# A change to a kernel

A Trainium2 kernel in raw Bass. Each change is traced through the code before it is run; then its result is given, and at the end why.

## The inputs

The reference program's inputs, by name, type and shape:

~~~text
x: float32 [4, 512, 256]
ctx_768: float32 [4, 64, 192]
L0_xattn_pre_w1: float32 [192, 256]
L0_xattn_pre_w2: float32 [256, 256]
L0_xattn_norm_w: float32 [4, 256]
L0_xattn_in_proj_w: float32 [4, 1024, 256]
L0_xattn_conv_w: float32 [4, 512, 4]
L0_xattn_conv_b: float32 [4, 512]
L0_xattn_x_proj_w: float32 [4, 48, 512]
L0_xattn_dt_proj_w: float32 [4, 512, 16]
L0_xattn_dt_proj_b: float32 [4, 512]
L0_xattn_A_log: float32 [4, 512, 16]
L0_xattn_D_param: float32 [4, 512]
L0_xattn_out_proj_w: float32 [4, 256, 512]
L0_xattn_final_norm_w: float32 [256]
L1_xattn_ln1_w: float32 [256]
L1_xattn_ln1_b: float32 [256]
L1_xattn_ln2_w: float32 [192]
L1_xattn_ln2_b: float32 [192]
L1_xattn_ln3_w: float32 [256]
L1_xattn_ln3_b: float32 [256]
L1_xattn_Wq: float32 [256, 256]
L1_xattn_Wkv: float32 [192, 512]
L1_xattn_Wproj: float32 [256, 256]
L1_xattn_bproj: float32 [256]
L1_xattn_W1: float32 [256, 1024]
L1_xattn_b1: float32 [1024]
L1_xattn_W2: float32 [1024, 256]
L1_xattn_b2: float32 [256]
~~~

## The kernel

This version passes the check below. Parts that the changes do not touch are left out, as marked.

~~~python
from contextlib import ExitStack
import concourse.bass as bass
from concourse import mybir
F32 = mybir.dt.float32
BF16 = mybir.dt.bfloat16
U32 = mybir.dt.uint32
ALU = mybir.AluOpType
ACT = mybir.ActivationFunctionType
AX_X = mybir.AxisListType.X
P = 128
B = 4
S = 512
PRE = 64
T = PRE + S
HALF = T // 2
D = 256
KD = D // P
DC = 192
KC = 2
PC = DC // KC
DI = 2 * D
ET = DI // P
NS = 16
R = D // 16
NX = R + 2 * NS
TAPS = 4
L = 4
UNITS = L * B
W = ET * T
BANK = 512
EPS = 1e-5
SMALL = 2.0 ** -6
HEADS = 16
HD = D // HEADS
GH = 8
HID = 4 * D
KH = HID // P
LN_EXP = "natural_log_exp_and_others"
SLOTS = 4
def mamba_xattn_kernel(nc, xT, ctxT, pre_w1, pre_w2, norm_w, in_w, conv_w, conv_b, x_w, dt_w, dt_b,
                       a_log, d_skip, out_w, fin_w, ln1, ln2, ln3, wq, wkv, wproj, bproj, w1, b1, w2, b2,
                       outT):
    with ExitStack() as top:
        def sb(name, shape, dt=F32, ctx=top):
            return ctx.enter_context(nc.sbuf_tensor(name, shape, dt))
        def sem(name):
            return top.enter_context(nc.semaphore(name))
        h = sb("h", [P, KD, B, T])
        ones = sb("ones", [P, P])
        ident = sb("ident", [P, P])
# ... lines 51 to 54 left out
def mamba_layers(nc, top, h, ones, ident, xT, ctxT, pre_w1, pre_w2, norm_w, in_w, conv_w, conv_b,
                 x_w, dt_w, dt_b, a_log, d_skip, out_w):
    with ExitStack() as ctx:
        def sb(name, shape, dt=F32):
            return ctx.enter_context(nc.sbuf_tensor(name, shape, dt))
        def psum(name, shape):
            return ctx.enter_context(nc.psum_tensor(name, shape, F32))
        def sem(name):
            return top.enter_context(nc.semaphore(name))
# ... lines 64 to 67 left out
        NPA = ET * TAPS + ET + ET + KD
# ... lines 69 to 73 left out
        cw = lambda et, k: par[:, et * TAPS + k:et * TAPS + k + 1]
        cb = lambda et: par[:, ET * TAPS + et:ET * TAPS + et + 1]
        dtb = lambda et: par[:, ET * TAPS + ET + et:ET * TAPS + ET + et + 1]
        nw = lambda kd: par[:, ET * TAPS + 2 * ET + kd:ET * TAPS + 2 * ET + kd + 1]
# ... lines 78 to 81 left out
        bcs = [sb(f"bcs{p}", [3 * 2 * NS, T], BF16) for p in range(2)]
        wexp = sb("wexp", [P, ET, T])
        ser = sb("ser", [P, ET, T])
        xn = wexp[:, 2:2 + KD, :]
        sq = ser[:, 0:KD, :]
        xraw = [wexp[:, 0, :], wexp[:, 1, :], ser[:, 2, :], ser[:, 3, :]]
        rest = ser[0:2 * NS, 0, :]
        rstd = sb("rstd", [P, T])
        xdbl = rstd[0:NX, :]
        eps = sb("eps", [P, 1])
        carrier = sb("carrier", [P, 1])
        pick = sb("pick", [3 * 2 * NS, 2 * NS], BF16)
        dA = [sb(f"dA{p}", [P, ET, T]) for p in range(3)]
        st = [sb(f"st{p}", [P, ET, T]) for p in range(SLOTS)]
        Bs = [sb(f"Bs{p}", [P, T]) for p in range(2)]
        Cs = [sb(f"Cs{p}", [P, T]) for p in range(SLOTS)]
        flat0 = st[0][:].rearrange("p e t -> p (e t)")
        flat1 = st[1][:].rearrange("p e t -> p (e t)")
# ... lines 100 to 119 left out
        par_cur = sem("par_cur")
# ... lines 121 to 123 left out
        rstd_ok = sem("rstd_ok")
        xn_ok = sem("xn_ok")
        xi_mm = sem("xi_mm")
        xraw_ok = sem("xraw_ok")
        conv_op = sem("conv_op")
        z_mm = sem("z_mm")
        z_copied = sem("z_copied")
        sz_ok = sem("sz_ok")
        xc_ok = sem("xc_ok")
        xp_mm = sem("xp_mm")
        xdbl_ok = sem("xdbl_ok")
        part_op = sem("part_op")
        dt_mm = sem("dt_mm")
        dtx_ok = sem("dtx_ok")
        sp_act = sem("sp_act")
        sp_op = sem("sp_op")
        ser_op = sem("ser_op")
        u_ok = sem("u_ok")
        bc_mm = sem("bc_mm")
        b_ok = sem("b_ok")
        c_ok = sem("c_ok")
        dA_ok = sem("dA_ok")
        dbu_ok = sem("dbu_ok")
        scanned = sem("scanned")
        c_mul = sem("c_mul")
        y_mm = sem("y_mm")
        y_out = sem("y_out")
        y_skip = sem("y_skip")
        gated = sem("gated")
        op_mm = sem("op_mm")
        op_out = sem("op_out")
        res_ok = sem("res_ok")
        SP_ACT, SER, PART = 6, 10, 5
        PLAN = ((0, None, (0,)), (0, "ss", (0, 1)), (2, "xi", (0, 1, 2)), (3, "xi", (3, 4)), (4, "xi", (5,)), (4, "op", (0,)),
                (5, "xi", (6,)), (5, "op", (1,)), (6, "xi", (7,)), (6, "op", (2,)), (7, "z", (0,)), (7, "op", (3,)),
                (8, "z", (1, 2, 3)), (9, "z", (4, 5)), (9, "xp", (0,)), (10, "xp", (1,)), (10, "dt", (0, 1)),
                (11, "dt", (2, 3)), (11, "z", (6,)), (12, "dt", (4, 5)), (13, "z", (7,)), (13, "dt", (6, 7)))
        FIRST = [(kind, c) for kind, n in (("ss", 2), ("xi", 2 * ET), ("z", 2 * ET), ("xp", 2), ("dt", 2 * ET))
                 for c in range(n)]
        AHEAD_BANKS = 4
        plan = [[(kind, c) if kind else None for at, kind, cs in PLAN if at == n for c in cs] for n in range(NS)]
        KINDS = {"ss": (ss_mm, ln_ms, 2), "xi": (xi_mm, xraw_ok, 2 * ET), "z": (z_mm, z_copied, 2 * ET),
                 "xp": (xp_mm, xdbl_ok, 2), "dt": (dt_mm, dtx_ok, 2 * ET), "op": (op_mm, op_out, 2 * KD)}
        DA_SLOT = [n % 3 for n in range(NS - 1)] + [1]
        DA_PREV = [max(m for m in range(-NS, n) if DA_SLOT[m % NS] == DA_SLOT[n]) for n in range(NS)]
        DECAYS = [(1,), (2, 3)] + [(n + 2,) for n in range(2, NS - 2)] + [(), (NS,)]
        CONVS = (3, 4, 6, 7)
        LAG = 2
        hs = lambda half: slice(HALF * half, HALF * half + HALF)
        def chunks(i, ahead):
            has_op = not (isinstance(i, int) and i < 1)
            return [[m if m and (has_op if m[0] == "op" else ahead) else None for m in step] for step in plan]
        def pj(i, m):
            rows = NX if m[0] == "xp" else P
            if isinstance(i, int) and i < 0:
                lo = FIRST.index(m) % AHEAD_BANKS * BANK
                return y_ps[0:rows, lo:lo + HALF]
            return pj_ps[0:rows, 0:HALF]
        def of_unit(i, m):
            return i - 1 if m[0] == "op" else i + 1
        def made(i, m):
            return KINDS[m[0]][0], KINDS[m[0]][2] * of_unit(i, m) + m[1] + 1
        def emptied(i, m):
            return KINDS[m[0]][1], KINDS[m[0]][2] * of_unit(i, m) + m[1] + 1
        def over_units(eng, unit):
            unit(0, 0, True)
            with eng.Fori(0, (UNITS - 2) // 2) as j:
                unit(2 * j + 1, 1, True)
                unit(2 * j + 2, 0, True)
            unit(UNITS - 1, (UNITS - 1) % 2, False)
        block = ctx.enter_context(nc.Block())
        @block.sync
        def _(sp):
# ... lines 197 to 200 left out
            for src, n in ((conv_w, ET * TAPS), (conv_b, ET), (dt_b, ET), (norm_w, KD)):
                sp.dma_start(par_all[:, :, o:o + n], src.rearrange("p (l e) -> p l e", l=L)).then_inc(par_in, 16)
                o += n
            sp.dma_start(h[:, 0, :, PRE:T], xT[0:P].rearrange("p (b t) -> p b t", b=B)).then_inc(x_in, 16)
            sp.dma_start(h[:, 1, :, PRE:T], xT[P:D].rearrange("p (b t) -> p b t", b=B)).then_inc(x_in, 16)
            def load_a(l):
                sp.dma_start(w_in[:], in_w[l].rearrange("(k p) e -> p k e", p=P)).then_inc(wA_in, 16)
                sp.dma_start(w_x[:], x_w[l].rearrange("(k p) e -> p k e", p=P)).then_inc(wA_in, 16)
                sp.dma_start(w_dt[2 * NS:NX, :], dt_w[l]).then_inc(wA_in, 16)
            def load_o(l):
                sp.dma_start(w_out[:], out_w[l].rearrange("(k p) e -> p k e", p=P)).then_inc(wO_in, 16)
# ... lines 212 to 222 left out
        def _(pool):
            nc.gpsimd.memset(ident[:], 0.0).then_inc(consts, 1)
            nc.gpsimd.memset(pick[:], 0.0).then_inc(consts, 1)
            pool.wait_ge(consts, 2)
            nc.gpsimd.affine_select(out=ident[:], in_=ident[:], compare_op=ALU.not_equal, fill=1.0, base=0,
                                    pattern=[[-1, P]], channel_multiplier=1).then_inc(consts, 1)
            for q in range(3):
                part = pick[2 * NS * q:2 * NS * (q + 1), :]
                pool.wait_ge(consts, 3 + q)
                nc.gpsimd.affine_select(out=part, in_=part, compare_op=ALU.not_equal, fill=1.0, base=0,
                                        pattern=[[-1, 2 * NS]], channel_multiplier=1).then_inc(consts, 1)
            def gate(m, p):
                pool.wait_ge(y_skip, m + 1)
                pool.wait_ge(sz_ok, m + 1)
                nc.gpsimd.tensor_tensor(xc[p][:], dt[p][:], sz[p][:], ALU.mult).then_inc(gated, 1)
            def residual(m, p):
                pool.wait_ge(op_out, 2 * KD * (m + 1))
                t = h[:, :, m % B, :]
                nc.gpsimd.tensor_tensor(t, t, dt[p][:, 0:KD, :], ALU.add).then_inc(res_ok, 1)
            def scaled_input(k, p, g):
                e = slice(2 * g, 2 * g + 2)
                pool.wait_ge(sp_op, 2 * k + g + 1)
                nc.gpsimd.tensor_tensor(u[p][:, e, :], dt[p][:, e, :], xc[p][:, e, :],
                                        ALU.mult).then_inc(u_ok, 1)
            def unit(i, p, ahead):
                q = 1 - p
                before = not (isinstance(i, int) and i == 0)
                for n in range(NS):
                    s = n % SLOTS
                    if ahead and n in (14, 15):
                        scaled_input(i + 1, q, n - 14)
                    pool.wait_ge(c_ok, NS * i + n + 1)
                    pool.wait_ge(scanned, NS * i + n + 1)
                    nc.gpsimd.tensor_tensor(st[s][:], st[s][:], Cs[s][:].unsqueeze(1).broadcast_to([P, ET, T]),
                                            ALU.mult).then_inc(c_mul, 1)
                    if before and n == 3:
                        gate(i - 1, q)
                    if before and n == 9:
                        residual(i - 1, q)
            scaled_input(0, 0, 0)
            scaled_input(0, 0, 1)
            over_units(pool, unit)
            last = UNITS - 1
            gate(last, last % 2)
            residual(last, last % 2)
        @block.tensor
        def _(pe):
            def chunk(i, q, m, before):
# ... lines 271 to 279 left out
                elif kind in ("xi", "z"):
                    if m == ("xi", 0):
                        pe.wait_ge(xn_ok, i + 2)
                        pe.wait_ge(wA_in, 48 * ((i + 1) // B + 1))
                    col = (et + (ET if kind == "z" else 0)) * P
# ... lines 285 to 289 left out
                elif kind == "dt":
                    if c == 0:
                        pe.wait_ge(xdbl_ok, 2 * (i + 2))
                    pairs = [(w_dt[2 * NS:NX, et * P:et * P + P], xdbl[2 * NS:NX, hs(half)])]
                elif kind == "op":
# ... lines 295 to 300 left out
                mm.then_inc(KINDS[kind][0], 1)
            def with_before(i, ahead):
                before = (i - 1, ("dt", 2 * ET - 1))
                out = []
                for step in chunks(i, ahead):
                    out.append([])
                    for m in step:
                        out[-1].append(m and (m, before))
                        before = (i, m) if m else before
                return out
            def spread(i, p, n, which):
                if which == 0:
                    if n == 0:
                        pe.wait_ge(part_op, PART * (i + 1))
                    if not (isinstance(i, int) and i == 0 and n == 0):
                        pe.wait_ge(c_ok, NS * i + n)
                else:
                    pe.wait_ge(b_ok, NS * i + n + 1)
                row = which * NS + n
                for half in range(2):
                    mm = nc.tensor.matmul(bc_ps[:, half, 0:HALF], pick[:, row:row + 1].broadcast_to([96, P]),
                                          bcs[p][:, hs(half)], start=True, stop=True)
                mm.then_inc(bc_mm, 1)
            def state_sum(i, n, cs):
                if n == 0 and 0 in cs:
                    if not (isinstance(i, int) and i == 0):
                        pe.wait_ge(y_out, i)
                if 0 in cs:
                    pe.wait_ge(c_mul, NS * i + n + 1)
                s = st[n % SLOTS][:].rearrange("p e t -> p (e t)")
                for c in cs:
                    lo, hi = c * BANK, min(W, (c + 1) * BANK)
                    mm = nc.tensor.matmul(y_ps[:, lo:hi], ident[:], s[:, lo:hi], start=n == 0, stop=n == NS - 1)
                if 4 in cs:
                    mm.then_inc(y_mm, 1)
            def unit(i, p, ahead):
                q = 1 - p
                steps = with_before(i, ahead)
                for n in range(NS):
                    todo = [(lambda m=m: chunk(i, q, *m)) if m else (lambda: None) for m in steps[n]]
                    todo += [lambda: None] * (3 - len(todo))
                    go = n < NS - 1 or ahead
                    nxt = (i, p, n + 1) if n < NS - 1 else (i + 1, q, 0)
                    old = (i, n - LAG) if n >= LAG else (i - 1, n - LAG + NS)
                    have = n >= LAG or not (isinstance(i, int) and i == 0)
                    todo[0]()
                    if go:
                        spread(*nxt, 1)
                    if have:
                        state_sum(*old, (0, 1, 2))
                    todo[1]()
                    if have:
                        state_sum(*old, (3, 4))
                    if n < NS - 2 or ahead:
                        spread(*((i, p, n + 2) if n < NS - 2 else (i + 1, q, n + 2 - NS)), 0)
                    todo[2]()
# ... lines 357 to 383 left out
        def _(act):
            def take_chunk(i, q, m):
                kind, c = m
                half, et = c % 2, c // 2
                k = i + 1
                src = pj(i, m)
                func, bias = ACT.Copy, 0.0
                act.wait_ge(*made(i, m))
                if kind == "ss":
                    if c == 0 and not (isinstance(k, int) and k == 0):
                        act.wait_ge(xn_ok, k)
                    dst, func, bias = rstd[:, hs(half)], ACT.Ln, eps[:, 0:1]
                elif kind == "xi":
                    dst = xraw[et][:, hs(half)]
                elif kind == "z":
                    if c == 0 and not (isinstance(k, int) and k < 2):
                        act.wait_ge(gated, k - 1)
                    dst = sz[q][:, et, hs(half)]
                elif kind == "xp":
                    if c == 0 and not (isinstance(k, int) and k == 0):
                        act.wait_ge(part_op, PART * k)
                        act.wait_ge(dt_mm, 2 * ET * k)
                    dst = xdbl[:, hs(half)]
                elif kind == "dt":
                    if c == 0:
                        act.wait_ge(xc_ok, k + 1)
                    dst, func, bias = u[q][:, et, hs(half)], ACT.Identity, dtb(et)
                elif kind == "op":
                    dst = dt[q][:, et, hs(half)]
                nc.scalar.activation(dst, src, func, bias=bias).then_inc(KINDS[kind][1], 1)
            def take_y(m, p):
                act.wait_ge(y_mm, NS * (m + 1))
                act.wait_ge(dA_ok, NS * (m + 1))
                nc.scalar.activation(dt[p][:].rearrange("p e t -> p (e t)"), y_ps[:, 0:W],
                                     ACT.Copy).then_inc(y_out, 1)
            def square(k, bsel):
                if not (isinstance(k, int) and k < 2):
                    act.wait_ge(scanned, NS * (k - 2) + 6)
                if not (isinstance(k, int) and k == 0):
                    act.wait_ge(sp_op, 2 * k)
                nc.scalar.activation(sq, h[:, :, bsel, :], ACT.Square).then_inc(squares, 1)
            def finish_rstd(k):
                act.wait_ge(ln_ms, 2 * k + 2)
                nc.scalar.activation(rstd[:], rstd[:], ACT.Exp, scale=-0.5).then_inc(rstd_ok, 1)
            def silu_z(k, p):
                act.wait_ge(z_copied, 2 * ET * k + 2 * ET)
                nc.scalar.activation(sz[p][:], sz[p][:], ACT.Silu).then_inc(sz_ok, 1)
                nc.scalar.preload_act_table_set(LN_EXP)
            def silu_xc(k, p):
                act.wait_ge(conv_op, TAPS * ET * (k + 1))
                if not (isinstance(k, int) and k < 2):
                    act.wait_ge(op_mm, 2 * KD * (k - 1))
                nc.scalar.activation(xc[p][:], u[p][:], ACT.Silu).then_inc(xc_ok, 1)
                nc.scalar.preload_act_table_set(LN_EXP)
            def softplus(k, p, g):
                e = slice(2 * g, 2 * g + 2)
                act.wait_ge(dtx_ok, 2 * ET * k + ET * (g + 1))
                if g == 1:
                    act.wait_ge(z_mm, 2 * ET * (k + 1))
                else:
                    if not (isinstance(k, int) and k < 2):
                        act.wait_ge(res_ok, k - 1)
                nc.scalar.activation(wexp[:, e, :], u[p][:, e, :], ACT.Abs).then_inc(sp_act, 1)
                act.wait_ge(sp_act, SP_ACT * k + 3 * g + 1)
                nc.scalar.activation(wexp[:, e, :], wexp[:, e, :], ACT.Exp, scale=-1.0).then_inc(sp_act, 1)
                act.wait_ge(sp_act, SP_ACT * k + 3 * g + 2)
                nc.scalar.activation(dt[p][:, e, :], wexp[:, e, :], ACT.Ln, bias=1.0).then_inc(sp_act, 1)
            def decay(i, p, n, ets):
                if 0 in ets:
                    if n == 0:
# ... lines 454 to 456 left out
                        layer = i // B
                        nc.scalar.activation(nega[:], nega_all[:, layer, :], ACT.Copy).then_inc(nega_cur, 1)
                        act.wait_ge(nega_cur, i + 1)
                    if not (isinstance(i, int) and i == 0 and DA_PREV[n] < 0):
# ... lines 461 to 466 left out
            def take_row(i, n, which):
                act.wait_ge(bc_mm, 2 * (NS * i + n) + which + 1)
                if which == 0:
                    if not (isinstance(i, int) and i == 0 and n < 2):
                        act.wait_ge(dbu_ok, NS * i + n - 1)
                    dst, ok = Bs[n % 2], b_ok
                else:
                    if not (isinstance(i, int) and i == 0 and n < SLOTS):
                        act.wait_ge(c_mul, NS * i + n - SLOTS + 1)
                    dst, ok = Cs[n % SLOTS], c_ok
                nc.scalar.activation(dst[:].rearrange("p (a c) -> p a c", a=2), bc_ps[:, :, 0:HALF],
                                     ACT.Copy).then_inc(ok, 1)
            def after_step(k, p, n):
                if n == 0:
                    finish_rstd(k)
                elif n == 8:
                    silu_xc(k, p)
                elif n == 11:
                    softplus(k, p, 0)
                elif n == 13:
                    softplus(k, p, 1)
                elif n == 14:
                    silu_z(k, p)
            def unit(i, p, ahead):
                q = 1 - p
                steps = chunks(i, ahead)
                for n in range(NS):
                    nxt = (i, p, n + 1) if n < NS - 1 else (i + 1, q, 0)
                    go = n < NS - 1 or ahead
                    if n == 0 and ahead:
                        square(i + 1, (i + 1) % B)
                    todo = [(lambda m=m: take_chunk(i, q, m)) if m else (lambda: None) for m in steps[n]]
                    todo += [lambda: None] * (3 - len(todo))
                    if n == LAG and not (isinstance(i, int) and i == 0):
                        take_y(i - 1, q)
                    ahd = [(i, p, m) if m < NS else (i + 1, q, 0) for m in DECAYS[n] if m < NS or ahead]
                    for m in ahd[:1]:
                        decay(*m, (0,))
                    todo[0]()
                    if go:
                        take_row(nxt[0], nxt[2], 1)
                    for m in ahd[:1]:
                        decay(*m, (1, 2))
                    todo[1]()
                    for m in ahd[:1]:
                        decay(*m, (3,))
                    if n < NS - 2 or ahead:
                        take_row(*((i, n + 2) if n < NS - 2 else (i + 1, n + 2 - NS)), 0)
                    todo[2]()
                    for m in ahd[1:]:
                        decay(*m, range(ET))
                    if ahead:
                        after_step(i + 1, q, n)
# ... lines 520 to 529 left out
            square(0, 0)
            for m in FIRST:
                if m == ("xi", 0):
                    finish_rstd(0)
                elif m == ("xp", 0):
                    silu_xc(0, 0)
                elif m == ("dt", 4):
                    softplus(0, 0, 0)
                take_chunk(-1, 0, m)
            softplus(0, 0, 1)
            act.wait_ge(a_neg, 1)
            take_row(0, 0, 0)
            decay(0, 0, 0, (0, 1, 2, 3))
            take_row(0, 0, 1)
            take_row(0, 1, 0)
            silu_z(0, 0)
# ... lines 546 to 550 left out
        def _(dve):
            def copy_params(k):
                if not (isinstance(k, int) and k == 0):
                    dve.wait_ge(dtx_ok, 2 * ET * k)
                nc.vector.tensor_copy(par[:], par_all[:, k // B, :]).then_inc(par_cur, 1)
                dve.wait_ge(par_cur, k + 1)
            def norm(k):
                dve.wait_ge(rstd_ok, k + 1)
                for kd in range(KD):
                    a = nc.vector.scalar_tensor_tensor(out=xn[:, kd, :], in0=h[:, kd, k % B, :], scalar=nw(kd),
                                                       in1=rstd[:], op0=ALU.mult, op1=ALU.mult)
                a.then_inc(xn_ok, 1)
            def skip(m, p):
                dve.wait_ge(y_out, m + 1)
                for et in range(ET):
                    a = nc.vector.scalar_tensor_tensor(out=dt[p][:, et, :], in0=xc[p][:, et, :],
                                                       scalar=dskip[:, m // B, et:et + 1],
                                                       in1=dt[p][:, et, :], op0=ALU.mult, op1=ALU.add)
                a.then_inc(y_skip, 1)
            def conv(k, p, et):
                if et == 0 and not (isinstance(k, int) and k < 2):
                    dve.wait_ge(dbu_ok, NS * (k - 1))
                dve.wait_ge(xraw_ok, 2 * (ET * k + et) + 2)
                base = TAPS * (ET * k + et)
                nc.vector.tensor_scalar(u[p][:, et, :], xraw[et], cw(et, TAPS - 1), cb(et),
                                        ALU.mult, ALU.add).then_inc(conv_op, 1)
                for j in range(1, TAPS):
                    dve.wait_ge(conv_op, base + j)
                    o = u[p][:, et, j:T]
                    nc.vector.scalar_tensor_tensor(out=o, in0=xraw[et][:, 0:T - j],
                                                   scalar=cw(et, TAPS - 1 - j), in1=o,
                                                   op0=ALU.mult, op1=ALU.add).then_inc(conv_op, 1)
            def split(k, p):
                n = 2 * NS
                dve.wait_ge(xdbl_ok, 2 * k + 2)
                if not (isinstance(k, int) and k < 2):
                    dve.wait_ge(c_ok, NS * (k - 1))
                part = [bcs[p][n * j:n * j + n, :] for j in range(3)]
                src = xdbl[0:n, :]
                for j in range(3):
                    nc.vector.tensor_copy(part[j], src).then_inc(part_op, 1)
                    dve.wait_ge(part_op, PART * k + 2 * j + 1)
                    if j < 2:
                        nc.vector.tensor_tensor(rest, src, part[j], ALU.subtract).then_inc(part_op, 1)
                        dve.wait_ge(part_op, PART * k + 2 * j + 2)
                        src = rest
            def softplus(k, p, g, ops):
                e = slice(2 * g, 2 * g + 2)
                w, s, l, x = wexp[:, e, :], ser[:, e, :], dt[p][:, e, :], u[p][:, e, :]
                if 0 in ops:
                    dve.wait_ge(sp_act, SP_ACT * k + 3 * g + 3)
                    nc.vector.tensor_scalar(s, w, 1.0 / 3.0, -0.5, ALU.mult, ALU.add).then_inc(ser_op, 1)
                if 1 in ops:
                    dve.wait_ge(ser_op, SER * k + 5 * g + 1)
                    nc.vector.tensor_tensor(s, s, w, ALU.mult).then_inc(ser_op, 1)
                if 2 in ops:
                    dve.wait_ge(ser_op, SER * k + 5 * g + 2)
                    nc.vector.scalar_tensor_tensor(out=s, in0=s, scalar=1.0, in1=w, op0=ALU.add,
                                                   op1=ALU.mult).then_inc(ser_op, 1)
                if 3 in ops:
                    dve.wait_ge(ser_op, SER * k + 5 * g + 3)
                    nc.vector.tensor_scalar(w, w, SMALL, None, ALU.is_lt).then_inc(ser_op, 1)
                if 4 in ops:
                    dve.wait_ge(ser_op, SER * k + 5 * g + 4)
                    nc.vector.memset(carrier[:], 0.0)
                    nc.vector.copy_predicated(l, w.bitcast(U32), s).then_inc(ser_op, 1)
                if 5 in ops:
                    dve.wait_ge(ser_op, SER * k + 5 * g + 5)
                    nc.vector.scalar_tensor_tensor(out=l, in0=x, scalar=0.0, in1=l, op0=ALU.max,
                                                   op1=ALU.add).then_inc(sp_op, 1)
            def unit(i, p, ahead):
                q = 1 - p
                first = isinstance(i, int) and i == 0
                for n in range(NS):
                    s = n % SLOTS
                    dve.wait_ge(b_ok, NS * i + n + 1)
                    if n == 0:
                        dve.wait_ge(u_ok, 2 * (i + 1))
                    if not (first and n < SLOTS):
                        dve.wait_ge(y_mm, NS * i + n - SLOTS + 1)
                    nc.vector.tensor_tensor(st[s][:], u[p][:], Bs[n % 2][:].unsqueeze(1).broadcast_to([P, ET, T]),
                                            ALU.mult).then_inc(dbu_ok, 1)
                    if n == 0:
                        if ahead:
                            copy_params(i + 1)
                    dve.wait_ge(dA_ok, NS * i + n + 1)
                    dve.wait_ge(dbu_ok, NS * i + n + 1)
                    f = st[s][:].rearrange("p e t -> p (e t)")
                    nc.vector.tensor_tensor_scan(f, dA[DA_SLOT[n]][:].rearrange("p e t -> p (e t)"), f, 0.0,
                                                 ALU.mult, ALU.add).then_inc(scanned, 1)
                    if n == 2 and not first:
                        skip(i - 1, q)
                    if ahead:
                        if n == 1:
                            norm(i + 1)
                        if n in CONVS:
                            conv(i + 1, q, CONVS.index(n))
                        if n == 11:
                            split(i + 1, q)
                        for g, ops in {13: ((0, range(6)),),
                                       14: ((1, range(6)),)}.get(n, ()):
                            softplus(i + 1, q, g, ops)
            nc.vector.memset(ones[:], 1.0 / D).then_inc(zeroed, 1)
            nc.vector.memset(dA[0][:, :, 0:1], 0.0).then_inc(zeroed, 1)
            nc.vector.memset(dA[1][:, :, 0:1], 0.0).then_inc(zeroed, 1)
# ... lines 656 to 662 left out
                                          "p (b t) -> p b t", b=B)).then_inc(h_pre, 1)
            dve.wait_ge(a_exp, 1)
            nc.vector.tensor_scalar(nega_all[:], nega_all[:], -1.0, None, ALU.mult).then_inc(a_neg, 1)
            dve.wait_ge(par_in, 96)
            dve.wait_ge(x_in, 32)
            copy_params(0)
            norm(0)
            for et in range(ET):
                conv(0, 0, et)
            split(0, 0)
            softplus(0, 0, 0, range(6))
            softplus(0, 0, 1, range(6))
            over_units(dve, unit)
            skip(UNITS - 1, (UNITS - 1) % 2)
def attention_block(nc, top, h, ones, ident, ctxT, fin_w, ln1, ln2, ln3, wq, wkv, wproj, bproj,
                    w1, b1, w2, b2, outT):
    with ExitStack() as ctx:
        def sb(name, shape, dt=F32):
            return ctx.enter_context(nc.sbuf_tensor(name, shape, dt))
        def psum(name, shape):
            return ctx.enter_context(nc.psum_tensor(name, shape, F32))
        def sem(name):
            return top.enter_context(nc.semaphore(name))
        CT = B * PRE
        QT = S // P
        G = D // P
        PAIRS = HEADS // 2
        PG = GH // 2
        SCALE = HD ** -0.5
# ... lines 692 to 717 left out
        xn = sb("xn_l1", [P, KD, S])
# ... lines 719 to 760 left out
        xn_ok = sem("l1_xn_ok")
        rs_ok = sem("rs_ok")
        stored = sem("stored")
        USES = ([("ms", "act"), ("mean1", "dve"), ("var1", "act")] + [(f"q{m}", "act") for m in range(G)]
                + [(f"o{g}", "act") for g in range(G)] + [(f"p{m}", "dve") for m in range(KD)]
                + [("mean3", "dve"), ("var3", "act"), ("pad", None)])
        MLP = KH + KD
        NAMES = [u for u, _ in USES]
        N_USES = len(USES) - 1
        N_ACT = sum(e == "act" for _, e in USES)
        N_DVE = sum(e == "dve" for _, e in USES)
        assert len(USES) % 2 == 0
        def v_ps(b):
            t = (sc[:].rearrange("p h k -> p (h k)"), tp[:].rearrange("p j t -> p (j t)"))[b // 2]
            return t[:, b % 2 * BANK:b % 2 * BANK + D]
        def bank(use):
            return pj[NAMES.index(use) % 2]
        def taken(b, use):
            at = NAMES.index(use)
            who = USES[at][1]
            n = sum(e == who for _, e in USES[:at + 1])
            return (by_act, N_ACT * b + n) if who == "act" else (by_dve, N_DVE * b + n)
        def before(use):
            at = NAMES.index(use) - 2
            ago = 0 if at >= 0 else 1
            at %= len(USES)
            if USES[at][1] is None:
                at -= 2
            return NAMES[at], ago
        def filled(b, use):
            return N_USES * b + NAMES.index(use) + 1
        block = ctx.enter_context(nc.Block())
        @block.sync
        def _(sp):
# ... lines 795 to 797 left out
            for t, src in ((fin_s, fin_w), (ln1_s, ln1), (ln3_s, ln3), (bp_s, bproj), (b1_s, b1), (b2_s, b2)):
                sp.dma_start(t[:], src).then_inc(w_in, 16)
            for t, src, ok in ((wq_s, wq, w_in), (wp_s, wproj, w_in), (w1_s, w1, mlp_w_in), (w2_s, w2, mlp_w_in)):
                sp.dma_start(t[:], src.rearrange("(k p) e -> p k e", p=P)).then_inc(ok, 16)
            with sp.Fori(0, B) as b:
                for kd in range(KD):
                    sp.wait_ge(mlp_out, MLP * b + KH + kd + 1)
                    sp.dma_start(outT[kd, b], res[:, kd, :]).then_inc(stored, 16)
            sp.wait_ge(stored, 16 * KD * (B + 1))
        @block.gpsimd
        def _(pool):
            nc.gpsimd.memset(kmask[:], 1.0).then_inc(consts, 1)
            nc.gpsimd.memset(vblk[:], 0.0).then_inc(consts, 1)
            pool.wait_ge(consts, 2)
            nc.gpsimd.affine_select(out=kmask[:], in_=kmask[:], compare_op=ALU.is_ge, fill=0.0, base=0,
                                    pattern=[[-HD, GH], [0, PRE]], channel_multiplier=1).then_inc(consts, 1)
            pool.wait_ge(consts, 3)
            nc.gpsimd.affine_select(out=kmask[:], in_=kmask[:], compare_op=ALU.is_ge, fill=0.0, base=HD - 1,
                                    pattern=[[HD, GH], [0, PRE]], channel_multiplier=-1).then_inc(consts, 1)
# ... lines 817 to 840 left out
            def begin(b, use):
                prev, ago = before(use)
                if not (ago and isinstance(b, int) and b == 0):
                    pe.wait_ge(*taken(b - ago, prev))
            def project(b, use, pairs, cols=S):
                begin(b, use)
                for n, (lhsT, rhs) in enumerate(pairs):
                    mm = nc.tensor.matmul(bank(use)[:, 0:cols], lhsT, rhs, start=n == 0, stop=n == len(pairs) - 1)
                mm.then_inc(pj_mm, 1)
# ... lines 850 to 873 left out
            def mean_of(t):
                return [(ones[:], t[:, k, :]) for k in range(KD)]
            def scores(b, t):
                if not (isinstance(b, int) and b == 0 and t == 0):
                    pe.wait_ge(shifted, QT * b + t)
                for g in range(G):
                    mm = nc.tensor.matmul(sc[:, g * GH:(g + 1) * GH, :].rearrange("p h k -> p (h k)"),
                                          qT[:, g, t * P:t * P + P], kblk[:, g].rearrange("p h k -> p (h k)"),
                                          start=True, stop=True)
                mm.then_inc(sc_mm, 1)
            def turn(b, t):
                pe.wait_ge(att_ok, QT * b + t + 1)
                pe.wait_ge(aT_ok, QT * b + t)
                e = ex[t % 2][:].rearrange("p (j two) k -> p j (two k)", two=2)
                for j in range(PAIRS):
                    mm = nc.tensor.transpose(tp[:, j, :], e[:, j, :], ident[:])
                mm.then_inc(tp_mm, 1)
            def hidden(m, *js):
                for j in js:
                    if j == 0:
                        pe.wait_ge(xn_ok, 2 * (m + 1))
                    elif j >= 2:
                        pe.wait_ge(mlp_out, MLP * m + j - 1)
                    for k in range(KD):
                        mm = nc.tensor.matmul(mj[j % 2][:], w1_s[:, k, j * P:j * P + P], xn3[:, k, :],
                                              start=k == 0, stop=k == KD - 1)
                    mm.then_inc(mlp_mm, 1)
            def result(m, j):
                pe.wait_ge(mlp_out, MLP * m + KH + j - 1)
                for k in range(KH):
                    if j == 0 and k in (0, KH // 2):
                        pe.wait_ge(gelu_ok, 2 * m + (1 if k == 0 else 2))
                    mm = nc.tensor.matmul(mj[j % 2][:], w2_s[:, k, j * P:j * P + P], hT[:, k, :],
                                          start=k == 0, stop=k == KH - 1)
                mm.then_inc(mlp_mm, 1)
# ... lines 909 to 956 left out
            def rstd(b, use, nth):
                act.wait_ge(pj_mm, filled(b, use))
                act.wait_ge(xh_ok, 3 * b + nth)
                nc.scalar.activation(rs[:], bank(use)[:], ACT.Ln, bias=eps[:, 0:1]).then_inc(by_act, 1)
                act.wait_ge(*taken(b, use))
                nc.scalar.activation(rs[:], rs[:], ACT.Exp, scale=-0.5).then_inc(rs_ok, 1)
            def shift(b, nth, ln, dst):
                act.wait_ge(xh_ok, 3 * b + nth)
                for k in range(KD):
                    a = nc.scalar.activation(dst[:, k, :], xm[:, k, :], ACT.Identity,
                                             bias=ln[:, KD + k:KD + k + 1])
                a.then_inc(xn_ok, 1)
# ... lines 969 to 988 left out
            def gelu(m):
                half = KH // 2
                for n in range(2):
                    act.wait_ge(mlp_out, MLP * m + half * (n + 1))
                    e = hT[:, half * n:half * n + half, :]
                    nc.scalar.activation(e, e, ACT.Gelu).then_inc(gelu_ok, 1)
                nc.scalar.preload_act_table_set(LN_EXP)
# ... lines 996 to 1022 left out
            def unload(b, t):
                act.wait_ge(tp_mm, QT * b + t + 1)
                nc.scalar.activation(aT[:, :, t * P:t * P + P], tp[:], ACT.Copy).then_inc(aT_ok, 1)
# ... lines 1026 to 1044 left out
            def scale(b, nth, src, dst, w):
                dve.wait_ge(rs_ok, 3 * b + nth + 1)
                for k in range(KD):
                    a = nc.vector.scalar_tensor_tensor(out=dst(k), in0=src(k), scalar=w[:, k:k + 1], in1=rs[:],
                                                       op0=ALU.mult, op1=ALU.mult)
                return a
            def centre(b, use, src):
                dve.wait_ge(pj_mm, filled(b, use))
                m = bank(use)[:].unsqueeze(1).broadcast_to([P, KD, S])
                nc.vector.tensor_tensor(xm[:], src[:], m, ALU.subtract).then_inc(by_dve, 1)
            def hidden_out(m, *js):
                for j in js:
                    dve.wait_ge(mlp_mm, MLP * m + j + 1)
                    nc.vector.tensor_scalar(hT[:, j, :], mj[j % 2][:], b1_s[:, j:j + 1], None,
                                            ALU.add).then_inc(mlp_out, 1)
            def result_out(m, j):
                dve.wait_ge(mlp_mm, MLP * m + KH + j + 1)
                dve.wait_ge(stored, 16 * KD * (m + 1))
                nc.vector.scalar_tensor_tensor(out=res[:, j, :], in0=mj[j % 2][:], scalar=b2_s[:, j:j + 1],
                                               in1=xr[:, j, :], op0=ALU.add, op1=ALU.add).then_inc(mlp_out, 1)
            def softmax_shift(b, t):
                p = t % 2
                dve.wait_ge(sc_mm, QT * b + t + 1)
                nc.vector.tensor_reduce(mx[p][:], sc[:], AX_X, ALU.max).then_inc(mx_ok, 1)
                dve.wait_ge(mx_ok, QT * b + t + 1)
                if t >= 2:
                    dve.wait_ge(tp_mm, QT * b + t - 1)
                nc.vector.tensor_tensor(ex[p][:], sc[:], mx[p][:].unsqueeze(2).broadcast_to([P, HEADS, PRE]),
                                        ALU.subtract).then_inc(shifted, 1)
# ... lines 1074 to 1104 left out
            def normalise(b, t):
                p = t % 2
                dve.wait_ge(ex_ok, QT * b + t + 1)
                nc.vector.tensor_reduce(den[p][:], ex[p][:], AX_X, ALU.add).then_inc(den_ok, 1)
                dve.wait_ge(den_ok, QT * b + t + 1)
                nc.vector.reciprocal(den[p][:], den[p][:]).then_inc(rden_ok, 1)
                dve.wait_ge(rden_ok, QT * b + t + 1)
                nc.vector.tensor_tensor(ex[p][:], ex[p][:], den[p][:].unsqueeze(2).broadcast_to([P, HEADS, PRE]),
                                        ALU.mult).then_inc(att_ok, 1)
# ... lines 1114 to 1119 left out
def kernel(**a):
# ... lines 1121 to 1126 left out
    def columns(v, p=P):
        return np.moveaxis(v.reshape(*v.shape[:-1], -1, p), -1, 0).reshape(p, -1)
    def per_channel(v):
        return v.reshape(L, ET, P, -1).transpose(2, 0, 1, 3).reshape(P, -1)
# ... lines 1131 to 1151 left out
    args = {n: nc.dram_tensor(n + "_dram", v.shape, mybir.dt.from_np(v.dtype), kind="ExternalInput").ap()
            for n, v in arrays.items()}
    outT = nc.dram_tensor("outT_dram", (KD, B, P, S), F32, kind="ExternalOutput").ap()
# ... lines 1155 to 1159 left out
~~~

## The check

Each version is built for the chip and then run in the instruction-level simulator with its race detector on. The run must end, and the outputs must be finite and agree with the reference within bounds. A version can fail by a data race, a semaphore race, a deadlock, NaN or inf, wrong values, a read of memory that it has not written, or a refusal by the build. The simulator fills memory that was never written with NaN and refuses most reads of bytes that still belong to an earlier tile.

## Change 1, to the kernel above

~~~diff
--- before.py
+++ after.py
@@ -85,11 +85,12 @@
         xn = wexp[:, 2:2 + KD, :]
         sq = ser[:, 0:KD, :]
         xraw = [wexp[:, 0, :], wexp[:, 1, :], ser[:, 2, :], ser[:, 3, :]]
-        rest = ser[0:2 * NS, 0, :]
+        rest = lambda j: ser[2 * NS * j:2 * NS * (j + 1), 3, :]
         rstd = sb("rstd", [P, T])
         xdbl = rstd[0:NX, :]
         eps = sb("eps", [P, 1])
         carrier = sb("carrier", [P, 1])
+        pool_carrier = sb("pool_carrier", [P, 1])
         pick = sb("pick", [3 * 2 * NS, 2 * NS], BF16)
         dA = [sb(f"dA{p}", [P, ET, T]) for p in range(3)]
         st = [sb(f"st{p}", [P, ET, T]) for p in range(SLOTS)]
@@ -132,7 +133,9 @@
         xc_ok = sem("xc_ok")
         xp_mm = sem("xp_mm")
         xdbl_ok = sem("xdbl_ok")
-        part_op = sem("part_op")
+        cast_ok = sem("cast_ok")
+        rest_ok = sem("rest_ok")
+        normed = sem("normed")
         dt_mm = sem("dt_mm")
         dtx_ok = sem("dtx_ok")
         sp_act = sem("sp_act")
@@ -153,7 +156,7 @@
         op_mm = sem("op_mm")
         op_out = sem("op_out")
         res_ok = sem("res_ok")
-        SP_ACT, SER, PART = 6, 10, 5
+        SP_ACT, SER = 6, 10
         PLAN = ((0, None, (0,)), (0, "ss", (0, 1)), (2, "xi", (0, 1, 2)), (3, "xi", (3, 4)), (4, "xi", (5,)), (4, "op", (0,)),
                 (5, "xi", (6,)), (5, "op", (1,)), (6, "xi", (7,)), (6, "op", (2,)), (7, "z", (0,)), (7, "op", (3,)),
                 (8, "z", (1, 2, 3)), (9, "z", (4, 5)), (9, "xp", (0,)), (10, "xp", (1,)), (10, "dt", (0, 1)),
@@ -231,6 +234,24 @@
                 pool.wait_ge(consts, 3 + q)
                 nc.gpsimd.affine_select(out=part, in_=part, compare_op=ALU.not_equal, fill=1.0, base=0,
                                         pattern=[[-1, 2 * NS]], channel_multiplier=1).then_inc(consts, 1)
+            def norm(k):
+                pool.wait_ge(rstd_ok, k + 1)
+                pool.wait_ge(par_cur, k + 1)
+                nc.gpsimd.tensor_tensor(xn, h[:, :, k % B, :], rstd[:].unsqueeze(1).broadcast_to([P, KD, T]),
+                                        ALU.mult).then_inc(normed, 1)
+                pool.wait_ge(normed, k + 1)
+                nc.gpsimd.tensor_tensor(pool_carrier[:], ident[:, 0:1], ident[:, 0:1], ALU.mult)
+                for kd in range(KD):
+                    a = nc.gpsimd.tensor_scalar(xn[:, kd, :], xn[:, kd, :], nw(kd), None, ALU.mult)
+                a.then_inc(xn_ok, 1)
+            def remainder(k, p, j):
+                pool.wait_ge(cast_ok, 3 * k + j + 1)
+                if j:
+                    pool.wait_ge(rest_ok, 2 * k + j)
+                n = 2 * NS
+                nc.gpsimd.tensor_tensor(rest(j + 1), rest(j) if j else xdbl[0:n, :], bcs[p][n * j:n * j + n, :],
+                                        ALU.subtract).then_inc(rest_ok, 1)
+                pool.wait_ge(rest_ok, 2 * k + j + 1)
             def gate(m, p):
                 pool.wait_ge(y_skip, m + 1)
                 pool.wait_ge(sz_ok, m + 1)
@@ -249,6 +270,11 @@
                 before = not (isinstance(i, int) and i == 0)
                 for n in range(NS):
                     s = n % SLOTS
+                    if ahead and n == 1:
+                        norm(i + 1)
+                    if ahead and n in (11, 13):
+                        pool.wait_ge(c_mul, NS * i + n)
+                        remainder(i + 1, q, (n - 11) // 2)
                     if ahead and n in (14, 15):
                         scaled_input(i + 1, q, n - 14)
                     pool.wait_ge(c_ok, NS * i + n + 1)
@@ -259,6 +285,9 @@
                         gate(i - 1, q)
                     if before and n == 9:
                         residual(i - 1, q)
+            norm(0)
+            remainder(0, 0, 0)
+            remainder(0, 0, 1)
             scaled_input(0, 0, 0)
             scaled_input(0, 0, 1)
             over_units(pool, unit)
@@ -311,7 +340,7 @@
             def spread(i, p, n, which):
                 if which == 0:
                     if n == 0:
-                        pe.wait_ge(part_op, PART * (i + 1))
+                        pe.wait_ge(cast_ok, 3 * (i + 1))
                     if not (isinstance(i, int) and i == 0 and n == 0):
                         pe.wait_ge(c_ok, NS * i + n)
                 else:
@@ -394,6 +423,12 @@
                         act.wait_ge(xn_ok, k)
                     dst, func, bias = rstd[:, hs(half)], ACT.Ln, eps[:, 0:1]
                 elif kind == "xi":
+                    if c == 0:
+                        act.wait_ge(par_cur, k + 1)
+                        if not (isinstance(k, int) and k < 2):
+                            act.wait_ge(dbu_ok, NS * (k - 1))
+                    nc.scalar.activation(u[q][:, et, hs(half)], src, ACT.Identity, bias=cb(et),
+                                         scale=cw(et, TAPS - 1))
                     dst = xraw[et][:, hs(half)]
                 elif kind == "z":
                     if c == 0 and not (isinstance(k, int) and k < 2):
@@ -401,7 +436,7 @@
                     dst = sz[q][:, et, hs(half)]
                 elif kind == "xp":
                     if c == 0 and not (isinstance(k, int) and k == 0):
-                        act.wait_ge(part_op, PART * k)
+                        act.wait_ge(cast_ok, 3 * k)
                         act.wait_ge(dt_mm, 2 * ET * k)
                     dst = xdbl[:, hs(half)]
                 elif kind == "dt":
@@ -429,8 +464,18 @@
                 act.wait_ge(z_copied, 2 * ET * k + 2 * ET)
                 nc.scalar.activation(sz[p][:], sz[p][:], ACT.Silu).then_inc(sz_ok, 1)
                 nc.scalar.preload_act_table_set(LN_EXP)
+            def cast(k, p, j):
+                if j == 0:
+                    act.wait_ge(xdbl_ok, 2 * k + 2)
+                    if not (isinstance(k, int) and k < 2):
+                        act.wait_ge(c_ok, NS * (k - 1))
+                else:
+                    act.wait_ge(rest_ok, 2 * k + j)
+                n = 2 * NS
+                nc.scalar.activation(bcs[p][n * j:n * j + n, :], rest(j) if j else xdbl[0:n, :],
+                                     ACT.Copy).then_inc(cast_ok, 1)
             def silu_xc(k, p):
-                act.wait_ge(conv_op, TAPS * ET * (k + 1))
+                act.wait_ge(conv_op, (TAPS - 1) * ET * (k + 1))
                 if not (isinstance(k, int) and k < 2):
                     act.wait_ge(op_mm, 2 * KD * (k - 1))
                 nc.scalar.activation(xc[p][:], u[p][:], ACT.Silu).then_inc(xc_ok, 1)
@@ -481,10 +526,15 @@
                     finish_rstd(k)
                 elif n == 8:
                     silu_xc(k, p)
+                elif n == 10:
+                    cast(k, p, 0)
                 elif n == 11:
                     softplus(k, p, 0)
+                elif n == 12:
+                    cast(k, p, 1)
                 elif n == 13:
                     softplus(k, p, 1)
+                    cast(k, p, 2)
                 elif n == 14:
                     silu_z(k, p)
             def unit(i, p, ahead):
@@ -533,9 +583,13 @@
                     finish_rstd(0)
                 elif m == ("xp", 0):
                     silu_xc(0, 0)
+                elif m == ("dt", 0):
+                    cast(0, 0, 0)
                 elif m == ("dt", 4):
+                    cast(0, 0, 1)
                     softplus(0, 0, 0)
                 take_chunk(-1, 0, m)
+            cast(0, 0, 2)
             softplus(0, 0, 1)
             act.wait_ge(a_neg, 1)
             take_row(0, 0, 0)
@@ -554,12 +608,6 @@
                     dve.wait_ge(dtx_ok, 2 * ET * k)
                 nc.vector.tensor_copy(par[:], par_all[:, k // B, :]).then_inc(par_cur, 1)
                 dve.wait_ge(par_cur, k + 1)
-            def norm(k):
-                dve.wait_ge(rstd_ok, k + 1)
-                for kd in range(KD):
-                    a = nc.vector.scalar_tensor_tensor(out=xn[:, kd, :], in0=h[:, kd, k % B, :], scalar=nw(kd),
-                                                       in1=rstd[:], op0=ALU.mult, op1=ALU.mult)
-                a.then_inc(xn_ok, 1)
             def skip(m, p):
                 dve.wait_ge(y_out, m + 1)
                 for et in range(ET):
@@ -568,36 +616,21 @@
                                                        in1=dt[p][:, et, :], op0=ALU.mult, op1=ALU.add)
                 a.then_inc(y_skip, 1)
             def conv(k, p, et):
-                if et == 0 and not (isinstance(k, int) and k < 2):
-                    dve.wait_ge(dbu_ok, NS * (k - 1))
                 dve.wait_ge(xraw_ok, 2 * (ET * k + et) + 2)
-                base = TAPS * (ET * k + et)
-                nc.vector.tensor_scalar(u[p][:, et, :], xraw[et], cw(et, TAPS - 1), cb(et),
-                                        ALU.mult, ALU.add).then_inc(conv_op, 1)
+                base = (TAPS - 1) * (ET * k + et)
                 for j in range(1, TAPS):
-                    dve.wait_ge(conv_op, base + j)
+                    if j > 1:
+                        dve.wait_ge(conv_op, base + j - 1)
                     o = u[p][:, et, j:T]
                     nc.vector.scalar_tensor_tensor(out=o, in0=xraw[et][:, 0:T - j],
                                                    scalar=cw(et, TAPS - 1 - j), in1=o,
                                                    op0=ALU.mult, op1=ALU.add).then_inc(conv_op, 1)
-            def split(k, p):
-                n = 2 * NS
-                dve.wait_ge(xdbl_ok, 2 * k + 2)
-                if not (isinstance(k, int) and k < 2):
-                    dve.wait_ge(c_ok, NS * (k - 1))
-                part = [bcs[p][n * j:n * j + n, :] for j in range(3)]
-                src = xdbl[0:n, :]
-                for j in range(3):
-                    nc.vector.tensor_copy(part[j], src).then_inc(part_op, 1)
-                    dve.wait_ge(part_op, PART * k + 2 * j + 1)
-                    if j < 2:
-                        nc.vector.tensor_tensor(rest, src, part[j], ALU.subtract).then_inc(part_op, 1)
-                        dve.wait_ge(part_op, PART * k + 2 * j + 2)
-                        src = rest
             def softplus(k, p, g, ops):
                 e = slice(2 * g, 2 * g + 2)
                 w, s, l, x = wexp[:, e, :], ser[:, e, :], dt[p][:, e, :], u[p][:, e, :]
                 if 0 in ops:
+                    if g == 1:
+                        dve.wait_ge(cast_ok, 3 * (k + 1))
                     dve.wait_ge(sp_act, SP_ACT * k + 3 * g + 3)
                     nc.vector.tensor_scalar(s, w, 1.0 / 3.0, -0.5, ALU.mult, ALU.add).then_inc(ser_op, 1)
                 if 1 in ops:
@@ -641,12 +674,8 @@
                     if n == 2 and not first:
                         skip(i - 1, q)
                     if ahead:
-                        if n == 1:
-                            norm(i + 1)
                         if n in CONVS:
                             conv(i + 1, q, CONVS.index(n))
-                        if n == 11:
-                            split(i + 1, q)
                         for g, ops in {13: ((0, range(6)),),
                                        14: ((1, range(6)),)}.get(n, ()):
                             softplus(i + 1, q, g, ops)
@@ -666,10 +695,8 @@
             dve.wait_ge(par_in, 96)
             dve.wait_ge(x_in, 32)
             copy_params(0)
-            norm(0)
             for et in range(ET):
                 conv(0, 0, et)
-            split(0, 0)
             softplus(0, 0, 0, range(6))
             softplus(0, 0, 1, range(6))
             over_units(dve, unit)
~~~

### Trace

1. Hunks, in order.
 - `rest` moves from `ser[0:32,0,:]` to `rest(j)=ser[32j:32j+32,3,:]`, and `pool_carrier` is new.
 - `part_op` gives way to `cast_ok`, `rest_ok` and `normed`. `PART` goes.
 - Pool gains `norm` (n=1), `remainder` (n=11, 13) and prologue calls.
 - PE `spread` waits on `cast_ok`.
 - ACT writes conv tap 3 plus bias into `u[q]` at each xi chunk. The xp wait is renamed. `cast` is added at n=10, 12, 13 and in the prologue. The `conv_op` total uses 3 per et.
 - DVE loses `norm`, `split` and the first conv op. Softplus g=1 waits on `cast_ok`.

2. Rows of `ser`. `rest(1)` is partitions 32..63 and `rest(2)` is 64..95, both of row 3. Row 3 is also `xraw[3]` and part of the g=1 softplus `s`.
 - Can the write meet conv et=3? `remainder(k,·,0)` waits `cast_ok >= 3k+1`. On ACT that cast follows `silu_xc`, which waited for every conv of k, so conv has finished.
 - Can softplus g=1 overwrite early? DVE waits `cast_ok >= 3*(k+1)`, so cast 2 has read `rest(2)`, and `remainder` 1 had read `rest(1)` before that.
 - Softplus g=0 uses rows 0..1, disjoint from row 3. The next `xraw[3]` write is on ACT, after cast 2 and after `square(k+1)` waited `sp_op >= 2*(k+1)`.

3. Counts. `cast_ok` gets 3 per unit from ACT only, and `rest_ok` 2 per unit from Pool only. For k=0: cast 0 makes 1, remainder 0 makes rest 1, cast 1 waits rest 1 and makes 2, remainder 1 waits cast 2 and makes rest 2, cast 2 waits rest 2 and makes 3. For k=5, the numbers are 16, 11, 17, 12, 18, and `spread(5,…,0,0)` waits 3*(5+1)=18. With k=15 the last is 48. No second engine increments any of them.

4. Removed `split` waits: `xdbl_ok 2k+2` and `c_ok NS*(k-1)`. Both reappear in `cast` j=0. The PE readers of `bcs[p]` of unit k-2 are spread matmuls whose rows ACT has copied out by that `c_ok`. Casts 1 and 2 follow on ACT.
 - `xdbl` is overwritten by the next `ss` in `rstd`. Its Pool reader is remainder 0, which ACT saw through `rest_ok` in cast 1. Its PE readers were seen through the dt chunks. This closes.

5. Pool `norm(k)`. It reads `rstd` after `rstd_ok k+1` and `nw` after `par_cur k+1`. It writes `wexp[:,2:4]`. The last users of those rows are DVE softplus k-1 and ACT, and `rstd_ok` follows `square(k)`, which waits `sp_op 2k`.
 - The in-place second pass waits `normed k+1`. The two `tensor_scalar` calls touch different kd, and the last increments `xn_ok`. Each Q7 core is FIFO and completion needs all eight, so the last one covers the first.
 - First k: is `h` loaded? `par_cur 1` follows DVE's `x_in >= 32` and its earlier `h_pre` instruction. `ident` feeds `pool_carrier`; Pool has waited `consts >= 3` and more. From k=4 on it reads a slot of h that Pool's own `residual(k-4)` wrote a unit or more before, and Pool's `c_mul` wait at n=11 of that unit covers that write.

6. `par` gained new reads on two engines, Pool and ACT. `copy_params(k+1)` waits `dtx_ok 2*ET*(k+1)`. Those dt chunks come on ACT after the xi chunks of k, which come after the xi matmuls, which waited `xn_ok`. Both readers are finished.

7. ACT at xi: `u[q]` is written before conv. The WAR wait moved with it: `dbu_ok NS*(k-1)`. For k=1, `u[1]` has had no user. For k=2 it waits 16, which is unit 0's last read of `u[0]`. Pool's scaled write and DVE's `x` read of unit k-2 precede that `dbu`.
 - The first activation has no increment. The following `xraw` copy increments `xraw_ok`. ACT is strict FIFO, so that increment covers the u write and also the PSUM read before the bank is released. DVE waits `2*(ET*k+et)+2`, both halves.
 - `scale=cw`, `bias=cb` are `[128,1]` pointers, which ACTIVATE takes. The value is src*cw3+cb over all T columns, the removed operation.

8. Conv counts. Base is 3*(4k+et). j=1 needs only `xraw_ok`; j=2 waits base+1; j=3 waits base+2. `silu_xc` waits 12*(k+1). For k=0, et=3, base is 9 and the final value 12. This agrees.

9. Does the new cross-engine loop hang? At ACT n=12, cast 1 waits for Pool's remainder 0, which sits before Pool step 11 and needs `c_mul 16i+11`. That needs C row 10 (ACT n=9) and scan 10, whose dA came at ACT n=8. Cast 0 was at ACT n=10.
 - At ACT n=13, cast 2 waits for remainder 1 before Pool step 13. It needs `c_mul 16i+13`, hence C row 12 (ACT n=11), scan 12 (dA at ACT n=10), B row 12 (ACT n=10), and cast 1. All are earlier on ACT. DVE reaches scan 12 before its n=13 softplus.
 - PE's `spread(i+1,q,0,0)` comes at PE n=14, after cast 2.
 - Pool n=1: `norm` needs `finish_rstd` (ACT n=0) and `copy_params` (DVE n=0). PE's xi at n=2 then follows. ACT's `par_cur` wait at n=2 needs only DVE n=0.
 - Prologue: ACT's cast 1 before dt 4 waits for Pool, which has norm(0) done; DVE g=1 waits cast 3, issued before ACT's g=1 softplus. No cycle. The last unit has `ahead` False and calls none of this.

10. Operand rules. Remainder inputs share a start partition (0/0, then 32/32), and the output starts at 32, then 64. All are SBUF, so Pool never touches PSUM. A Pool instruction reading what another core wrote needs a wait, as the Trainium skill's GPSIMD reference says; remainder 1 has `rest_ok 2k+1`. That reference gives no rule against an output on another 32-partition start, though it says each core works on its native 16; this stays the residual doubt. Casts read and write equal partitions. bf16 beside fp32 was already mixed in the removed subtraction.

11. Space and names: `pool_carrier` holds 4 bytes a partition; the total cannot be formed with lines omitted, and growth is small. Two semaphores net are added. The hidden parts of `chunk` and `decay` are not judged; the diff leaves them as they were.

12. Weighing: no unordered access, stale count or cycle was found. The riskiest new access is Pool writing `rest(j)` over `xraw[3]` in `ser` row 3. It is closed on one side by ACT's order from `silu_xc` to `cast`, and on the other by `dve.wait_ge(cast_ok, 3 * (k + 1))`. The remaining risk is the shifted output partitions on Pool. The forecast is a pass.

Verdict before the run: it passes the check (chance of passing: 82 in 100).

### Result

The version passed the check.

## Why change 1 passed

A near version failed with a data race:

~~~text
RaceCondition: Serialization hazard (Pool instruction with Q7 core 0 reading SBUF partitions 32-47 then Pool instruction with Q7 core 2 reading SBUF partitions 32-47): the earlier instruction is Pool instruction #16 and engine Pool is only synchronized with Pool instructions through #15 when the current instruction issues; two Q7 cores both reading, or both writing, the same 16 SBUF partitions at the same time can corrupt data and hang the Pool engine (seen on trn2 hardware). Make the Pool engine wait for the earlier instruction's completion before it issues the current one.
Earlier instruction:
[cut]
~~~

From that version to this one:

~~~diff
--- before.py
+++ after.py
@@ -91,4 +91,5 @@
         eps = sb("eps", [P, 1])
         carrier = sb("carrier", [P, 1])
+        pool_carrier = sb("pool_carrier", [P, 1])
         pick = sb("pick", [3 * 2 * NS, 2 * NS], BF16)
         dA = [sb(f"dA{p}", [P, ET, T]) for p in range(3)]
@@ -240,4 +241,5 @@
                                         ALU.mult).then_inc(normed, 1)
                 pool.wait_ge(normed, k + 1)
+                nc.gpsimd.tensor_tensor(pool_carrier[:], ident[:, 0:1], ident[:, 0:1], ALU.mult)
                 for kd in range(KD):
                     a = nc.gpsimd.tensor_scalar(xn[:, kd, :], xn[:, kd, :], nw(kd), None, ALU.mult)
@@ -250,4 +252,5 @@
                 nc.gpsimd.tensor_tensor(rest(j + 1), rest(j) if j else xdbl[0:n, :], bcs[p][n * j:n * j + n, :],
                                         ALU.subtract).then_inc(rest_ok, 1)
+                pool.wait_ge(rest_ok, 2 * k + j + 1)
             def gate(m, p):
                 pool.wait_ge(y_skip, m + 1)
@@ -271,4 +274,5 @@
                         norm(i + 1)
                     if ahead and n in (11, 13):
+                        pool.wait_ge(c_mul, NS * i + n)
                         remainder(i + 1, q, (n - 11) // 2)
                     if ahead and n in (14, 15):
~~~

`remainder` is the fragile place. With Q7 cores counted from the operand's start partition, `rest(1)` and `bcs[p][32:64]` are read at partitions 32-47 by core 0. An ordinary 128-partition Pool operand starting at 0 has core 2 there.

The near version's message names that order: core 0 reading 32-47, then core 2 reading them, with the earlier instruction not yet waited for. The likely pair is `remainder(0, 0, 1)` followed by `scaled_input(0, 0, 0)`, whose only wait was on `sp_op`. This version ends `remainder` with `pool.wait_ge(rest_ok, 2 * k + j + 1)`, here `rest_ok >= 2`, so the shifted instruction is complete before Pool issues more.

The opposite order arises in the loop: a full-width multiply comes before `remainder`. `pool.wait_ge(c_mul, NS * i + n)` covers it: at n=11 the multiplies of steps 0 to 10 are complete, at n=13 those of 0 to 12. What its absence alone gives was not run. In the prologue, `remainder(0, 0, 0)` follows `norm(0)` through `xn_ok`, the matmuls and `cast_ok`.

The rule comes from the message and the settled start-relative core mapping. The `pool_carrier` line is not tied to this message, and its purpose is not shown.

The trace in hindsight. The forecast was right. Its counts and wait chains recompute correctly; Step 3's counts and step 9's order on ACT and Pool carry most of the pass.

The real risk was only touched. Step 10 left "an output on another 32-partition start" as a doubt and named no line that closes it; the message concerns reads too. Neither the trailing `rest_ok` wait nor the `c_mul` wait was examined as a fence between Q7 cores, though step 9 used the latter for deadlock. Step 12 named the `ser` row 3 overlap as riskiest instead. The result settles step 10's doubt for the checker; the chip was not run. The left-out parts of `chunk` and `decay` stay unjudged, and step 11 formed no space total.

To carry over. When work moves to Pool on operands that start above partition 0, map each operand's partitions to Q7 cores from its start, and check for a completion wait both before and after it against neighbours with another mapping, even where they share no data.
